# A change to a kernel

A Trainium2 kernel in raw Bass. Each change is traced through the code before it is run; then its result is given, and at the end why.

## The inputs

From the reference program:

~~~python
kernel_name = 'mk_macaron_d2_jaxref_r8_f7df9a'
~~~

The reference program's inputs, by name, type and shape:

~~~text
L0_attn_x: float32 [2, 1024, 256]
L0_attn_ln1_g: float32 [256]
L0_attn_ln1_b: float32 [256]
L0_attn_ln2_g: float32 [256]
L0_attn_ln2_b: float32 [256]
L0_attn_tm_decay: float32 [256]
L0_attn_tm_first: float32 [256]
L0_attn_tm_mk: float32 [1, 1, 256]
L0_attn_tm_mv: float32 [1, 1, 256]
L0_attn_tm_mr: float32 [1, 1, 256]
L0_attn_Wk: float32 [256, 256]
L0_attn_Wv: float32 [256, 256]
L0_attn_Wr: float32 [256, 256]
L0_attn_Wo: float32 [256, 256]
L0_attn_cm_mk: float32 [1, 1, 256]
L0_attn_cm_mr: float32 [1, 1, 256]
L0_attn_Wkey: float32 [1024, 256]
L0_attn_Wval: float32 [256, 1024]
L0_attn_Wcr: float32 [256, 256]
L0_ffn_gate_w: float32 [256, 8]
L0_ffn_w_gate: float32 [8, 256, 176]
L0_ffn_w_up: float32 [8, 256, 176]
L0_ffn_w_down: float32 [8, 176, 256]
L0_ffn_sw_gate: float32 [256, 352]
L0_ffn_sw_up: float32 [256, 352]
L0_ffn_sw_down: float32 [352, 256]
L1_attn_W_in: float32 [768, 256]
L1_attn_b_in: float32 [768]
L1_attn_W_out: float32 [256, 256]
L1_attn_b_out: float32 [256]
L1_ffn_gate_w: float32 [256, 32]
L1_ffn_wg: float32 [32, 256, 96]
L1_ffn_wu: float32 [32, 256, 96]
L1_ffn_wd: float32 [32, 96, 256]
L1_ffn_sg: float32 [256, 192]
L1_ffn_su: float32 [256, 192]
L1_ffn_sd: float32 [192, 256]
~~~

## The kernel

This version passes the check below. Parts that the changes do not touch are left out, as marked.

~~~python
import math
from contextlib import ExitStack
import concourse.bass as bass
from concourse import mybir
F32 = mybir.dt.float32
F32R = mybir.dt.float32r
I32 = mybir.dt.int32
ACT = mybir.ActivationFunctionType
ALU = mybir.AluOpType
AX = mybir.AxisListType
P = 128
D = 256
KD = D // P
BATCH, SEQ = 2, 1024
NTOK = BATCH * SEQ
BT = 512
NB = NTOK // BT
NT = BT // P
TT = NTOK // P
ST = SEQ // P
EPS = 1e-5
BIG = 16384.0
ROUND = 8388608.0
# ... lines 24 to 29 stand in the diff
    def __init__(self, experts, top, width, parts):
        self.E, self.K, self.H, self.parts = experts, top, width, parts
        self.part = width // parts
        self.down_at = 2 * KD * width
        self.EW = self.down_at + parts * D
        self.TILES = (NTOK * top + experts * (P - 1)) // P
        self.PAIRS = -(-self.TILES // 2)
        self.ROWS = 2 * self.PAIRS * P
        self.NG = NT * top
        fewer = lambda k: top - 1 - k if top > 2 else 0
        pages = lambda t, k: top * (t + 1) + experts * (P - 1) // P - fewer(k)
        self.early = [[-(-pages(t, k) // 2) for k in range(top)] for t in range(TT)]
        assert self.early[-1][-1] == self.PAIRS
    def tiles_in(self, i):
        return min(2, self.TILES - 2 * i)
LY = [Layer(8, 2, 176, 2), Layer(32, 6, 96, 1)]
LAYER = [LY[0], LY[0], LY[1], LY[1]]
PAIR0 = [0, LY[0].PAIRS, 2 * LY[0].PAIRS, 2 * LY[0].PAIRS + LY[1].PAIRS]
GATHER0 = [0, NB * LY[0].NG, 2 * NB * LY[0].NG, 2 * NB * LY[0].NG + NB * LY[1].NG]
SH0, SH1 = 3, 2
CW0 = 3 * D
H1 = LY[1].H
EWS = 4 * H1 + D
HID = 8
SQW = KD * D
VEC = ["ln1_g", "ln1_b", "ln2_g", "ln2_b", "tm_first", "tm_mk", "tm_mv", "tm_mr", "cm_mk", "cm_mr"]
VCOL = {n: KD * i for i, n in enumerate(VEC)}
NV = KD * len(VEC)
SETS = ["k1", "k1p", "k2", "q1", "q1p", "ss", "q2", "rn", "v1", "v2"]
WCOL = {"k1": 0, "k1p": 1, "k2": 2, "q1": 3, "q1p": 4, "q2": 5, "v1": 6, "v2": 7}
TAKEN = {"k1": 1, "k1p": 2, "q1": 3, "q1p": 4, "rn": 5, "v1": 6, "v2": 7}
class Chunk:
    def __init__(self, i, kind, f, b, c, n, bank, group, prods):
        self.i, self.kind, self.f, self.b, self.c, self.bank, self.group = i, kind, f, b, c, bank, group
        self.first, self.last = c == 0, c == n - 1
        self.prods = prods
        self.H = H1 if kind in ("s1", "s3") else P
def chunk_table():
    table, runs, group, prods = [], {}, [0], [0]
    def add(key, kind, f, b, n, banks):
        first = len(table)
        for c in range(n):
            if kind != "c":
                prods[0] += 1
            table.append(Chunk(len(table), kind, f, b, c, n, banks[c % len(banks)], group[0], prods[0]))
        runs[key] = (table[first:], group[0])
        group[0] += 1
    for b, banks in enumerate(((2, 2, 6), (2, 6, 2), (6, 2, 6), (2, 6, 2))):
        add(("s", 0, b), "s0", 0, b, SH0, banks)
    for b in range(NB):
        add(("c", b), "c", None, b, HID, (2, 3))
    for b, banks in enumerate(((2, 2, 2), (2, 6, 2), (6, 2, 6), (2, 6, 2))):
        add(("s", 1, b), "s0", 1, b, SH0, banks)
    for f in (2, 3):
        for b in range(NB):
            add(("s", f, b), ("s1", "s3")[f - 2], f, b, SH1, (2,) if f == 2 else (2, 6))
    return table, runs
CH, RUN = chunk_table()
GROUP = {key: g for key, (_, g) in RUN.items()}
def stage_chunks(s):
    return RUN["c", s - 2][0] if 2 <= s < 2 + NB else []
STAGES = 2 + NB
DRAIN = [ch for b in range(NB) for ch in RUN["s", 1, b][0]]
def program(nc, x_in, w0s, w0e, wsq, wa0, w1, wsh1, win, wout, gate0, gate1, vecs, rope, bcol, brow, ident_in, tri_in, cvec_in, xd, yd, out):
    place = [32 * -(-nc.sbuf_base // 32)]
    def sb(name, shape, dt, at=None):
        size = 4
        for n in shape[1:]:
            size *= n
        if at is None:
            at = place[0]
            place[0] += 32 * -(-size // 32)
        return nc.alloc_sbuf_tensor_at(name, shape, dt, offset=at)
    def area(at):
        upto = [at]
        def inside(name, shape, dt):
            n = 4 * math.prod(shape[1:])
            at = upto[0]
            upto[0] += 32 * -(-n // 32)
            return sb(name, shape, dt, at)
        return inside, upto
    with ExitStack() as ctx:
        def sem(name):
            return ctx.enter_context(nc.semaphore(name))
# ... lines 114 to 150 left out
        xnt = sb("xnt", [P, TT, D], F32)
# ... lines 152 to 218 left out
        BCOL = inside("BCOL", [P, 8], F32)
        BROW = inside("BROW", [P, D], F32)
        XF = inside("XF", [P, 2, KD, BT], F32)
        assert upto[0] <= tb_at
        qt_at = upto[0]
        QT = inside("QT", [P, 2, KD, BT], F32)
        KB = inside("KB", [P, 2, KD, BT], F32)
        SQ = inside("SQ", [P, KD, BT], F32)
        TA = inside("TA", [P, BT], F32)
        TB = inside("TB", [P, BT], F32)
        RN = inside("RN", [P, NT], F32)
        xh31_at = upto[0]
        XH[3, 1] = inside("XH3_1", [P, 2, KD, BT], F32R)
        assert upto[0] <= tb_end, (upto[0], tb_end)
        X32 = G[:, 0:4, :].rearrange("p (k a) d -> p k (a d)", k=KD)
        inside, upto = area(r1_at)
        S1 = inside("S1", [P, 2, BT], F32)
        HL1 = inside("HL1", [P, 2, 2, BT], F32R)
        stage1 = inside("stage1", [P, SH1, EWS], F32)
        early_ring = [inside(f"XHe{i}", [P, 2, KD, BT], F32R) for i in range(2)]
        for b in range(NB):
            XH[2, b] = early_ring[b % 2]
        assert upto[0] <= tb_at
        XH[3, 0] = ring
        E1 = LY[1].E
        inside, upto = area(ring_at)
        WDH = inside("WDH", [P, E1, D], F32R)
        XH[3, 2] = inside("XH3_2", [P, 2, KD, BT], F32R)
        XH[3, 3] = inside("XH3_3", [P, 2, KD, BT], F32R)
        S3 = inside("S3", [P, 2, BT], F32)
        HL3 = inside("HL3", [P, 2, 2, BT], F32R)
        assert upto[0] <= xh31_at
        WDF = sb("WDF", [P, E1, LY[1].EW], F32R, w_at)
        WDL = WDF[:, :, LY[1].down_at:]
        WDR = WE[:, :].rearrange("p (e n) -> p e n", e=E1)[:, :, LY[1].down_at:]
        hTp = sb("hTp", [P, 2, 2, 2, P], F32R, ht_at)
        emap2 = sb("emap2", [1, P], I32, base_at)
        ps = ctx.enter_context(nc.psum_tensor("ps", [P, 8, BT], F32))
        YB, A_BANK, B_BANK = 0, 4, 6
        ROUTE, TURN2 = 4, 5
        TX, TGU, THT, TY = 0, 1, 3, 7
        def twofold(f, q):
            return f >= 2
        def norm_bank(n):
            return A_BANK if n + 3 >= NB else B_BANK
        def freed(f, q):
            return max(q - 1, PAIR0[f]) if twofold(f, q) else q
        def up_bank(f, q):
            return A_BANK if twofold(f, q) and q % 2 else TGU
        def down_bank(f, q):
            if f < 2:
                return TY
            return A_BANK + 1 if twofold(f, q) and q % 2 else 3
        S_of = {"s0": S0, "c": S0, "s1": S1, "s3": S3}
        HL_of = {"s0": HL0, "c": HL0, "s1": HL1, "s3": HL3}
        def halves(ch):
            if ch.kind == "s0":
                at = lambda part, a, n: W0S[:, (2 * ch.c + part) * CW0 + a:(2 * ch.c + part) * CW0 + a + n]
                return ([[at(p, k * P, P) for p in range(2)] for k in range(KD)],
                        [[at(p, D + k * P, P) for p in range(2)] for k in range(KD)],
                        [at(p, 2 * D, D) for p in range(2)])
            if ch.kind in ("s1", "s3"):
                at = lambda part, a, n, h=P: WS1[0:h, (2 * ch.c + part) * EWS + a:(2 * ch.c + part) * EWS + a + n]
                return ([[at(p, k * H1, H1) for p in range(2)] for k in range(KD)],
                        [[at(p, (2 + k) * H1, H1) for p in range(2)] for k in range(KD)],
                        [at(p, 4 * H1, D, H1) for p in range(2)])
            at = lambda part, a, n: WH[:, (2 * ch.c + part) * SQW + a:(2 * ch.c + part) * SQW + a + n]
            return ([[at(p, k * P, P) for p in range(2)] for k in range(KD)], None, [at(p, D, D) for p in range(2)])
        def square(i, k, a, n):
            return WSQ[:, i * SQW + k * D + a:i * SQW + k * D + a + n]
        WK, WV, WR, WO, WCR = range(5)
        def col(name, k):
            return vec[:, VCOL[name] + k:VCOL[name] + k + 1]
        def tiles_of(b):
            return slice(b * NT, (b + 1) * NT)
        consts_in, consts_ready, raw_in = sem("consts_in"), sem("consts_ready"), sem("raw_in")
        x_landed = [sem(f"x_landed{b}") for b in range(NB)]
        raw_landed = [sem(f"raw_landed{i}") for i in range(SH0)]
        wa_in, x_split = sem("wa_in"), sem("x_split")
        hi_split, w_ready = sem("hi_split"), sem("w_ready")
# ... lines 299 to 305 stand in the diff
            def __init__(self, name, parts=("hi", "lo")):
                self.var, self.inv, self.scale = sem(name + "_var"), sem(name + "_inv"), sem(name + "_scale")
                self.rows, self.turned = sem(name + "_rows"), sem(name + "_turned")
                if "hi" in parts:
                    self.hi = sem(name + "_hi")
                if "lo" in parts:
                    self.lo = sem(name + "_lo")
        F_NORM = [NormSems(f"nf{f}") for f in range(4)]
        T1_NORM, T2_NORM, AT_NORM = NormSems("nt1", ()), NormSems("nt2"), NormSems("nat", ("hi",))
        class RouteSems:
            def __init__(self):
                self.logits = sem("rt_logits")
                self.zed = sem("rt_zed")
                self.score = sem("rt_score")
                self.mask = sem("rt_mask")
                self.ranked = sem("rt_ranked")
                self.slots = sem("rt_slots")
                self.ecol = sem("rt_ecol")
                self.erow = sem("rt_erow")
                self.emap = sem("rt_emap")
                self.wt = sem("rt_wt")
        class ChunkSems:
            def __init__(self):
                self.gu = sem("ck_gu")
                self.silu = sem("ck_silu")
                self.prod = sem("ck_prod")
                self.hi = sem("ck_hi")
                self.lo = sem("ck_lo")
                self.down = sem("ck_down")
                self.sum = sem("ck_sum")
        class TileSems:
            def __init__(self):
                self.turned = sem("tl_turned")
                self.xT = sem("tl_xT")
                self.gu = sem("tl_gu")
                self.silu = sem("tl_silu")
                self.hid = sem("tl_hid")
                self.hturned = sem("tl_hturned")
                self.hT = sem("tl_hT")
                self.hlo = sem("tl_hlo")
                self.down = sem("tl_down")
                self.y = sem("tl_y")
                self.landed = [sem(f"tl_landed{i}") for i in range(X_RING)]
                self.sent = [sem(f"tl_sent{i}") for i in range(Y_RING)]
        class Mix0Sems:
            def __init__(self):
                self.aff1 = sem("a0_aff1")
                self.aff2 = sem("a0_aff2")
                self.dl1 = sem("a0_dl1")
                self.dl2 = sem("a0_dl2")
                self.mk = sem("a0_mk")
                self.mr = sem("a0_mr")
                self.mv = sem("a0_mv")
                self.pk = sem("a0_pk")
                self.pr = sem("a0_pr")
                self.pv = sem("a0_pv")
                self.po = sem("a0_po")
                self.kw = sem("a0_kw")
                self.sg = sem("a0_sg")
                self.narg = sem("a0_narg")
                self.ex = sem("a0_ex")
                self.wm = sem("a0_wm")
                self.xa = sem("a0_xa")
                self.ckm = sem("a0_ckm")
                self.crm = sem("a0_crm")
                self.psr = sem("a0_psr")
                self.sr = sem("a0_sr")
                self.xx = sem("a0_xx")
                self.edge = [sem("a0_edge1"), sem("a0_edge2")]
        class AttnSems:
            def __init__(self):
                self.made = sem("at_made")
                self.taken = sem("at_taken")
                self.krot = sem("at_krot")
                self.k2 = sem("at_k2")
                self.squares = sem("at_squares")
                self.std = sem("at_std")
                self.qrot = sem("at_qrot")
                self.q2 = sem("at_q2")
                self.wo = sem("at_wo")
                self.y = sem("at_y")
                self.add = sem("at_add")
                self.rn = sem("at_rn")
            def used(self, eng, s, n):
                g, name = 2 * s + n // len(SETS), SETS[n % len(SETS)]
                if name in TAKEN:
                    eng.wait_ge(self.taken, len(TAKEN) * g + TAKEN[name])
                else:
                    eng.wait_ge({"k2": self.k2, "q2": self.q2, "ss": self.std}[name], g + 1)
            def ready(self, eng, g, name):
                eng.wait_ge(self.made, len(SETS) * g + SETS.index(name) + 1)
        RT, CK, TL, A0, A1 = RouteSems(), ChunkSems(), TileSems(), Mix0Sems(), AttnSems()
        pieces = [(w0s[c], W0S, 2 * c * CW0, CW0) for c in range(SH0)] + [(wa0[h], WH, 2 * h * SQW, SQW) for h in range(HID)]
        SPLIT0, SPLIT1 = SH0, SH0 + HID
        SPLIT2 = SPLIT1 + SH1
        def pairs_of(dram):
            return dram.rearrange("(n a p) d -> n p a d", a=2, p=P)
# ... lines 403 to 408 stand in the diff
        @block.sync
        def _(sp):
            for dst, src in ((ident, ident_in), (vec, vecs), (cvec, cvec_in)):
                sp.dma_start(dst[:], src).then_inc(consts_in, 16)
            x_blocks = x_in.rearrange("(b a p) d -> b p a d", b=NB, p=P)
            for b in range(NB):
                sp.dma_start(XT[:, tiles_of(b), :], x_blocks[b]).then_inc(x_landed[b], 16)
                if b == 0:
                    sp.dma_start(rest[:, 0, 0:KD * 8], gate0).then_inc(raw_in, 16)
                    sp.dma_start(val[:, 0:2, :].rearrange("p a e -> p (a e)"), gate1).then_inc(raw_in, 16)
                    sp.dma_start(val[:, 2:6, :].rearrange("p a e -> p (a e)"), tri_in).then_inc(raw_in, 16)
            for i in range(SPLIT0):
                src, _, _, n = pieces[i]
                sp.dma_start(stage[:, i, 0:n], src).then_inc(raw_landed[i], 16)
            rows, left = NTOK, LY[0].ROWS
            while left:
                n = min(rows, left)
                sp.dma_start(xd[0][LY[0].ROWS - left:LY[0].ROWS - left + n], x_in[0:n]).then_inc(filled[0], 16)
                left -= n
            sp.dma_start(W0E[:], w0e).then_inc(w0e_in, 16)
            for i in range(SPLIT0, SPLIT1):
                sp.dma_start(raw_wa[i - SPLIT0][:, :], pieces[i][0]).then_inc(wa_in, 16)
            sp.dma_start(WSQ[:], wsq).then_inc(wsq_in, 16)
            def tiles(f, between=None):
                ly = LAYER[f]
                q0, q1 = PAIR0[f], PAIR0[f] + ly.PAIRS
                behind = 6 if f < 2 else 7
                def send(q):
# ... lines 437 to 443 stand in the diff
                        sp.wait_ge(TL.turned, q - X_RING + 1)
                    m = ly.tiles_in(i)
                    sp.dma_start(xd_in[:, q % X_RING, 0:m], pairs_of(xd[f // 2])[i][:, 0:m]).then_inc(TL.landed[q % X_RING], 16)
                    if between:
                        between(i)
                    if i >= behind:
                        send(q - behind)
                for q in range(q1 - behind, q1):
                    send(q)
            sp.wait_ge(w_ready, SPLIT0)
            tiles(0)
            sp.wait_ge(g_used, GATHER0[1])
            for r in range(LY[1].ROWS // NTOK):
                sp.dma_start(xd[1][r * NTOK:(r + 1) * NTOK], x_in).then_inc(filled[1], 16)
            sp.wait_ge(CK.gu, RUN["c", 3][0][-1].i + 1)
            sp.wait_ge(CK.gu, RUN["s", 1, 1][0][-1].i + 1)
            sp.wait_ge(F_NORM[1].lo, 2)
            sp.wait_ge(RT.logits, 4 + 2)
            sp.wait_ge(A0.crm, NB)
            sp.dma_start(W0E[:], w0e).then_inc(w0e_in, 16)
            sp.wait_ge(CK.sum, GROUP["c", 3] + 1)
            def next_weights(i):
                if i == 1:
                    sp.wait_ge(CK.sum, GROUP["s", 1, 3] + 1)
                    sp.wait_ge(RT.logits, 4 + 4)
                if i % 2 == 1 and i < 17:
                    g = i // 2
                    n = 4 * LY[1].EW
                    sp.dma_start(WE[:, g * n:(g + 1) * n], w1[g]).then_inc(w1_in, 16)
            tiles(1, next_weights)
            sp.wait_ge(TL.y, PAIR0[2])
            for c in range(SH1):
                sp.dma_start(stage1[:, c, :], wsh1[c]).then_inc(sh1_in, 16)
            def attention_weights(i):
                if i == 3:
                    sp.wait_ge(CK.sum, GROUP["s", 2, 3] + 1)
                    for dst, src in ((WIN, win), (COS, rope[0]), (SIN, rope[1]), (WOUT, wout), (BCOL, bcol), (BROW, brow)):
                        sp.dma_start(dst[:], src).then_inc(att_in, 16)
            sp.wait_ge(F_NORM[2].lo, NB)
            tiles(2, attention_weights)
            sp.wait_ge(CK.sum, GROUP["s", 3, 3] + 1)
            tiles(3)
            for t in range(TT):
                sp.wait_ge(g_used, GATHER0[3] + (t + 1) * LY[1].K)
                sp.dma_start(out[t * P:(t + 1) * P], XT[:, t, :]).then_inc(out_sent, 16)
            sp.wait_ge(out_sent, 16 * TT)
        @block.gpsimd
        def _(pool):
            def split(i, raw, dst, start, n):
                nc.gpsimd.tensor_scalar(dst[:, start:start + n], raw, 1.0, 0.0, ALU.mult, ALU.add).then_inc(hi_split, 1)
                pool.wait_ge(hi_split, i + 1)
                nc.gpsimd.tensor_tensor(dst[:, start + n:start + 2 * n], raw, dst[:, start:start + n].bitcast(F32),
                                        ALU.subtract).then_inc(w_ready, 1)
            def shared_weights(i):
                _, dst, start, n = pieces[i]
                pool.wait_ge(raw_landed[i], 16)
                split(i, stage[:, i, 0:n], dst, start, n)
            def power(out_, in_, n):
                return nc.gpsimd.tensor_tensor(out_, in_, minus_half[:, :].broadcast_to([P, n]), ALU.pow)
            def inverse(norm, b):
                pool.wait_ge(norm.var, b + 1)
                power(rs[:, 1, tiles_of(b)], rs[:, 0, tiles_of(b)], NT).then_inc(norm.inv, 1)
            def inverse_lead(b):
                pool.wait_ge(T1_NORM.var, b + 1)
                power(lead[:, 2:4, :].rearrange("p a t -> p (a t)"), lead[:, 0:2, :].rearrange("p a t -> p (a t)"),
                      2 * NT).then_inc(T1_NORM.inv, 1)
            def scatter_tile(f, t):
                ly = LAYER[f]
                b = t // NT
                if t == 0 and f % 2 == 0:
                    pool.wait_ge(filled[f // 2], 16 * (-(-ly.ROWS // NTOK)))
                if t % NT == 0:
# ... lines 516 to 523 stand in the diff
            def gather(f, t):
                ly = LAYER[f]
                for m in range(t * ly.K, (t + 1) * ly.K):
                    _, k, n = gather_of(f, m)
                    if k == 0 or ly.early[t][k] > ly.early[t][k - 1]:
                        sent_upto(pool, PAIR0[f] + ly.early[t][k])
                    if n >= G_RING:
                        pool.wait_ge(g_used, n - G_RING + 1)
                    nc.gpsimd.indirect_dma_start(G[:, n % G_RING, :], None, yd[f // 2][0:min(ly.early[t][k] * 2, ly.TILES) * P, :],
                                                 bass.IndirectOffsetOnAxis(ap=slot_of[:, t, k:k + 1], axis=0)).then_inc(g_landed[n % G_RING], 16)
            pool.wait_ge(consts_ready, 1)
            inverse(F_NORM[0], 0)
            inverse(F_NORM[0], 1)
            shared_weights(0)
            inverse(F_NORM[0], 2)
            shared_weights(1)
            inverse(F_NORM[0], 3)
            shared_weights(2)
            for b in range(NB):
                scatter(0, b)
            pool.wait_ge(wa_in, 16 * HID)
            for i in range(SPLIT0, SPLIT1):
                _, dst, start, n = pieces[i]
                split(i, raw_wa[i - SPLIT0][:, :], dst, start, n)
            pool.wait_ge(w_ready, SPLIT1)
            def difference(b, which, done):
                nc.gpsimd.tensor_tensor(Dl[:, :, :], Hb[which][:, :, 1:BT + 1], Hb[which][:, :, 0:BT], ALU.subtract).then_inc(done, 1)
            for t in range(TT):
                gather(0, t)
                if t == 4:
                    inverse_lead(0)
                if t == 7:
                    pool.wait_ge(A0.aff1, 1)
                    difference(0, 0, A0.dl1)
                if t == 9:
                    inverse_lead(1)
            for s in range(1, STAGES):
                b1, b2, n, r = s, s - 1, s - 3, s - 4
                if 0 <= b2 < NB:
                    inverse(T2_NORM, b2)
                if 0 <= b1 < NB:
                    pool.wait_ge(A0.aff1, b1 + 1)
                    if b1 >= 2:
                        pool.wait_ge(A0.crm, b1 - 1)
                    difference(b1, 0, A0.dl1)
                if 0 <= n < NB:
                    inverse(F_NORM[1], n)
                if 0 <= b2 < NB:
                    pool.wait_ge(A0.aff2, b2 + 1)
                    if b1 < NB:
                        pool.wait_ge(A0.mv, b1 + 1)
                    else:
                        pool.wait_ge(A0.crm, b2)
                    difference(b2, 1, A0.dl2)
                    pool.wait_ge(T2_NORM.rows, NT * (b2 + 1))
                    pool.wait_ge(A0.xa, b2 + 1)
                    nc.gpsimd.tensor_tensor(XT[:, tiles_of(b2), :], XT[:, tiles_of(b2), :], XA[:, b2 % 2], ALU.add).then_inc(A0.xx, 1)
                if b1 + 1 < NB:
                    inverse_lead(b1 + 1)
                if 0 <= r < NB:
                    scatter(1, r)
            inverse(F_NORM[1], NB - 1)
            for b in range(STAGES - 4, NB):
                scatter(1, b)
            for t in range(10):
                gather(1, t)
                if t in (3, 7):
                    inverse(F_NORM[2], t // NT)
            scatter_tile(2, 0)
            gather(1, 10)
            scatter_tile(2, 1)
            gather(1, 11)
            gather(1, 12)
            scatter_tile(2, 2)
            for t in range(13, TT):
                gather(1, t)
            for t in range(3, TT):
                scatter_tile(2, t)
            for t in range(TT):
                gather(2, t)
# ... lines 604 to 610 left out
        def _(pe):
# ... lines 612 to 627 left out
            def rank(f, b, bank):
                E = LAYER[f].E
# ... lines 630 to 800 left out
            def first_prepare():
                chunks = [ch for b in range(NB) for ch in RUN["s", 0, b][0]]
                def turned(b):
                    if b:
                        pe.wait_ge(F_NORM[0].hi, b)
                    turn(F_NORM[0], b, xnt, B_BANK)
                def first_logits(b):
# ... lines 808 to 810 left out
                    E = LY[0].E
# ... lines 812 to 848 left out
            def route_turn(b):
                if b:
                    pe.wait_ge(RT.score, NB * 2 + b)
                turn(F_NORM[2], b, xnt, TURN2)
            def route_logits(b):
                pe.wait_ge(F_NORM[2].hi, b + 1)
                E = LY[1].E
# ... lines 856 to 897 left out
            def lead_in(i):
                if i == 15:
                    pe.wait_ge(wsq_in, 16)
                    turn(T1_NORM, 0, xnt, A_BANK)
# ... lines 902 to 911 left out
            def mixing():
# ... lines 913 to 919 left out
                for s in range(1, STAGES):
# ... lines 921 to 923 left out
                    for j in range(max(8, len(chunks))):
                        if j < len(chunks):
                            step(chunks[j])
                        if j == 0 and t1:
                            pe.wait_ge(A0.xa, b1)
                            turn(T1_NORM, b1, xnt, A_BANK)
                        if j == 1 and t2:
                            if b2 > 0:
                                pe.wait_ge(A0.sr, b2)
                            turn(T2_NORM, b2, xnt, B_BANK)
# ... lines 934 to 939 left out
                        if j == 5 and nn:
# ... lines 941 to 948 left out
                            turn(F_NORM[1], n, xnt, norm_bank(n))
# ... lines 950 to 970 left out
                for d, ch in enumerate(DRAIN):
# ... lines 972 to 979 left out
                    if d == 3:
                        turn(F_NORM[1], NB - 1, xnt, A_BANK)
# ... lines 982 to 1026 left out
            def logits_of(b):
                pe.wait_ge(F_NORM[3].hi, b + 1)
                E = LY[1].E
# ... lines 1030 to 1035 left out
            def next_turn(b):
                if b:
                    pe.wait_ge(F_NORM[3].lo, b)
                turn(F_NORM[3], b, xnt, B_BANK)
# ... lines 1040 to 1043 left out
            def first_turns(i):
                if i == 44:
                    turn(AT_NORM, 0, xnt, B_BANK)
                if i == 55:
                    pe.wait_ge(AT_NORM.hi, 1)
                    turn(AT_NORM, 1, xnt, B_BANK)
            def window():
# ... lines 1051 to 1053 left out
                turn(AT_NORM, 2, xnt, B_BANK)
# ... lines 1055 to 1066 left out
                turn(AT_NORM, 3, xnt, B_BANK)
# ... lines 1068 to 1101 left out
        def _(act):
# ... lines 1103 to 1106 left out
            def rows(norm, b, src):
                act.wait_ge(norm.scale, b + 1)
                for a in range(NT):
                    t = b * NT + a
                    fn(xnt[:, t, :], src[:, a, :], ACT.Identity, bias=rs[:, 2, t:t + 1], scale=rs[:, 1, t:t + 1]).then_inc(norm.rows, 1)
# ... lines 1112 to 1114 left out
            def score(f, b, bank):
                E = LAYER[f].E
# ... lines 1117 to 1280 left out
            def lead_rows(b, first=0, end=NT):
# ... lines 1282 to 1284 left out
                for a in range(first, end):
                    t = b * NT + a
                    fn(XA[:, b % 2, a, :], XT[:, t, :], ACT.Identity, bias=lead[:, 4, a:a + 1], scale=lead[:, 2, a:a + 1])
                    fn(xnt[:, t, :], XT[:, t, :], ACT.Identity, bias=lead[:, 5, a:a + 1], scale=lead[:, 3, a:a + 1]).then_inc(T1_NORM.rows, 1)
# ... lines 1289 to 1467 left out
        def _(dve):
# ... lines 1469 to 1516 left out
            def zed(f, b, bank):
                E = LAYER[f].E
# ... lines 1519 to 1523 left out
            def chosen(f, b):
                ly = LAYER[f]
                E, K, W8 = ly.E, ly.K, ly.E + 8
# ... lines 1527 to 1535 left out
                else:
                    st.do(nc.vector.tensor_reduce(tot[:, 0, tiles_of(b)], t8[:, :, 0:K], AX.X, ALU.add))
                    st.sync()
                    st.do(ts(tot[:, 0, tiles_of(b)], tot[:, 0, tiles_of(b)], 1e-20, None, ALU.add))
                st.do(nc.vector.memset(t8[:, :, K:8], -1.0))
# ... lines 1541 to 1563 left out
            def slots(f, b, bank):
                ly = LAYER[f]
                E = ly.E
# ... lines 1567 to 1644 left out
            def weights(f, b):
                for k in range(0, LAYER[f].K, 2):
                    weight_pair(f, b, k)
            def weight_pair(f, b, k):
                ly = LAYER[f]
                E, K = ly.E, ly.K
# ... lines 1651 to 1659 left out
                if k + 2 == K:
                    stt(wt[:, tiles_of(b), 0:K], wt[:, tiles_of(b), 0:K], 0.5, tot[:, 1, tiles_of(b)].unsqueeze(2).broadcast_to([P, NT, K]),
# ... lines 1662 to 1693 left out
            def gathered(f, m):
                t, k, n = gather_of(f, m)
                if m % LAYER[f].NG == 0:
# ... lines 1697 to 1702 left out
            def gathered_all(f, first=0, end=None):
                for m in range(first, NB * LAYER[f].NG if end is None else end):
                    gathered(f, m)
            def tiles(f, per_pair, after, beside=None, ahead=None, between=None):
# ... lines 1707 to 1732 left out
                for q in range(q0, q1):
# ... lines 1734 to 1745 left out
                    rounds = ly.K // 2
# ... lines 1747 to 1749 left out
                    for _ in range(per_pair):
                        m = done[0]
                        if m < NB * ly.NG and q - q0 >= ly.early[m // ly.K][m % ly.K] + after:
# ... lines 1753 to 1814 left out
            def route_stats(b):
                dve.wait_ge(g_used, GATHER0[1] + (b + 1) * LY[0].NG)
# ... lines 1817 to 1833 left out
            def prepare2(first):
                NG = LY[0].NG
                assert first == 3 * NG
# ... lines 1837 to 1840 left out
                gathered_all(1, first + 4, 4 * NG - 2)
                route_slots(2)
                gathered_all(1, 4 * NG - 2)
# ... lines 1844 to 1892 left out
            def lead_in(i):
                if i == 11:
                    dve.wait_ge(g_used, GATHER0[0] + LY[0].NG)
# ... lines 1896 to 1901 left out
                if i == 17:
                    dve.wait_ge(g_used, GATHER0[0] + 2 * LY[0].NG)
# ... lines 1904 to 1909 left out
            def lead_out(m):
                last = GATHER0[1] - LY[0].K
# ... lines 1912 to 2000 left out
            def residual(b):
                dve.wait_ge(AT_NORM.rows, NT * (b + 1))
                st.do(tt(XT[:, tiles_of(b), :], XT[:, tiles_of(b), :], xnt[:, tiles_of(b), :], ALU.add))
# ... lines 2004 to 2046 left out
            def first_turns(i):
                NG = LY[1].NG
                if i in (35, 47, 59):
                    b = (i - 35) // 12
                    dve.wait_ge(g_used, GATHER0[2] + (b + 1) * NG)
# ... lines 2052 to 2065 left out
            def window(first):
                f = 3
                NG = LY[1].NG
# ... lines 2069 to 2079 left out
                gathers(4 * NG - m[0])
# ... lines 2081 to 2083 left out
                dve.wait_ge(g_used, GATHER0[2] + 4 * NG)
# ... lines 2085 to 2150 left out
            dve.wait_ge(g_used, GATHER0[1])
# ... lines 2152 to 2165 left out
def expert_table(gate, up, down, ly):
    import numpy as np
    E, H = ly.E, ly.H
# ... lines 2169 to 2222 left out
~~~

## The check

Each version is built for the chip and then run in the instruction-level simulator with its race detector on. The run must end, and the outputs must be finite and agree with the reference within bounds. A version can fail by a data race, a semaphore race, a deadlock, NaN or inf, wrong values, a read of memory that it has not written, or a refusal by the build. The simulator fills memory that was never written with NaN and refuses most reads of bytes that still belong to an earlier tile. The race detector takes semaphore waits and drains, with what follows from them, as order. Queue order serves between TensorE's matmuls and transposes, except in the row-tile case below; on another engine it does not order a compute instruction's write after an earlier compute instruction's read, whatever the distance. It also counts as data races, when nothing orders them, two engines on one PSUM bank and 32-partition quadrant, reads included; two matmuls from different row tiles of one tiling mode into one bank and quadrant; and two Pool instructions in which different Q7 cores both read or both write the same 16 partitions, the cores being counted from each operand's start partition. A wait on an engine's compute instruction covers its earlier compute instructions. Most reads of SBUF or PSUM bytes last written under another tensor's name are refused, padding included.

## Change 1, to the kernel above

~~~diff
--- before.py
+++ after.py
@@ -24,6 +24,7 @@
 FAR = 4194304.0
 X_RING, Y_RING, G_RING = 4, 3, 8
 LAG = 2
+IN_FLIGHT = 4
 PARTS0 = 0
 HALVED0 = 0
 class Layer:
@@ -299,7 +300,7 @@
         ew_hi, ew_lo = sem("ew_hi"), sem("ew_lo")
         w0e_in, wsq_in, w1_in, sh1_in, att_in = sem("w0e_in"), sem("wsq_in"), sem("w1_in"), sem("sh1_in"), sem("att_in")
         filled = [sem("filled0"), sem("filled1")]
-        scattered = [sem(f"scattered{f}") for f in range(4)]
+        scattered = [sem(f"scattered{i}") for i in range(IN_FLIGHT)]
         g_landed = [sem(f"g_landed{i}") for i in range(G_RING)]
         g_used, out_sent, dv = sem("g_used"), sem("out_sent"), sem("dv")
         class NormSems:
@@ -403,6 +404,9 @@
         def sent_upto(eng, n):
             for i in range(Y_RING):
                 eng.wait_ge(TL.sent[i], 16 * len(range(i, n, Y_RING)))
+        def scattered_upto(eng, n):
+            for i in range(IN_FLIGHT):
+                eng.wait_ge(scattered[i], 16 * len(range(i, n, IN_FLIGHT)))
         def gather_of(f, m):
             return m // LAYER[f].K, m % LAYER[f].K, GATHER0[f] + m
         block = ctx.enter_context(nc.Block())
@@ -437,7 +441,7 @@
                     sp.wait_ge(TL.y, q + 1)
                     m = ly.tiles_in(q - q0)
                     sp.dma_start(pairs_of(yd[f // 2])[q - q0][:, 0:m], yo[:, q % Y_RING, 0:m]).then_inc(TL.sent[q % Y_RING], 16)
-                sp.wait_ge(scattered[f], 16 * NB * ly.NG)
+                scattered_upto(sp, GATHER0[f] + NB * ly.NG)
                 for i in range(ly.PAIRS):
                     q = PAIR0[f] + i
                     if i >= X_RING:
@@ -516,8 +520,11 @@
                     pool.wait_ge(RT.slots, NB * f + b + 1)
                     pool.wait_ge(F_NORM[f].rows, NT * (b + 1))
                 for k in range(ly.K):
+                    n = GATHER0[f] + t * ly.K + k
+                    if n >= IN_FLIGHT:
+                        pool.wait_ge(scattered[n % IN_FLIGHT], 16 * (n // IN_FLIGHT))
                     nc.gpsimd.indirect_dma_start(xd[f // 2][:, :], bass.IndirectOffsetOnAxis(ap=slot_of[:, t, k:k + 1], axis=0),
-                                                 xnt[:, t, :], None).then_inc(scattered[f], 16)
+                                                 xnt[:, t, :], None).then_inc(scattered[n % IN_FLIGHT], 16)
             def scatter(f, b):
                 for t in range(b * NT, (b + 1) * NT):
                     scatter_tile(f, t)
~~~

### Trace

1. Hunks, in order.
 - Hunk 1 adds the constant `IN_FLIGHT = 4`.
 - Hunk 2 replaces the semaphores `scattered{f}`, one per layer pass f, by `scattered{i}` for i in 0..3. The list still has four entries, with another meaning of the index.
 - Hunk 3 adds the helper `scattered_upto(eng, n)`, which waits on all four.
 - Hunk 4 changes the SP wait at the head of `tiles(f)` from one wait on `scattered[f]` to `scattered_upto(sp, GATHER0[f] + NB * ly.NG)`.
 - Hunk 5 numbers each scatter DMA with `n`, makes Pool wait for scatter n-4 before scatter n is issued, and moves the increment to `scattered[n % IN_FLIGHT]`. The touched buffers are `xnt` (read), `slot_of` (read) and `xd` in DRAM (written). None is moved or resized.

2. Names and scope. `IN_FLIGHT` stands at module level beside `X_RING`, and every use is inside `program`. The printed lines give no other meaning to it.
 In `scatter_tile`, `n` is assigned, so it is local to that function. The Pool body also uses `n` for `_, dst, start, n = pieces[i]` and for `n = s - 3` in the stage loop. Does the new assignment disturb `if 0 <= n < NB: inverse(F_NORM[1], n)`? It does not: there is no `nonlocal`, so the stage loop's `n` keeps its value. `scatter_tile(2, 0)` and `scatter(1, r)` therefore leave the outer value alone.

3. The numbering. `NG = NT * top`, with NT = 512/128 = 4: LY[0].NG = 8 and LY[1].NG = 24. NB = 2048/512 = 4.
 `GATHER0 = [0, 32, 64, 160]`, and the last pass ends at 160 + 96 = 256.
 Inside a pass, `n = GATHER0[f] + t * ly.K + k` with TT = 16. For f = 0, K = 2, n runs 0..31. For f = 1 it runs 32..63. For f = 2, K = 6, it runs 64..159, and for f = 3, 160..255. There is no gap and no repeat across passes, so one running ring over four semaphores is well defined.

4. Is the issue order the order of n? Pass 0: `for b in range(NB): scatter(0, b)`, giving t = 0..15 in order.
 Pass 1: the loop runs s = 1..5, as STAGES = 6, with r = s - 4. So r = 0 at s = 4 and r = 1 at s = 5. Then `for b in range(STAGES - 4, NB)` gives b = 2, 3. The order is 0, 1, 2, 3.
 Pass 2: `scatter_tile(2, 0)`, `scatter_tile(2, 1)`, `scatter_tile(2, 2)`, then `for t in range(3, TT)`. That is in order as well, with gathers of pass 1 between them; gathers use `g_landed`, not `scattered`.
 Pass 3 is issued in lines left out (604 to 610), so its order cannot be read here.

5. The Pool wait by hand. n = 0..3: no wait, each DMA raises its own semaphore to 16.
 n = 4: `wait_ge(scattered[0], 16 * 1)`, which scatter 0 alone supplies. n = 5 waits for 16 on `scattered[1]`, supplied by scatter 1.
 n = 32, the first of pass 1: `wait_ge(scattered[0], 128)`. Earlier members of the slot are 0, 4, ..., 28, eight DMAs, 8 × 16 = 128.
 n = 100: slot 0, wait 16 × 25 = 400; members 0..96 in steps of 4 are 25 DMAs, 400.
 n = 255: slot 3, wait 16 × 63 = 1008; members 3..251 are 63 DMAs, 1008. The final count is 1024 per semaphore, below the 1536 that one pass of 96 DMAs put on `scattered[2]` before the change.
 Each wait asks for exactly what was already issued, never for a DMA later in the queue, so Pool cannot wait for itself.

6. Could a wait be met by the wrong increments? The Trainium skill, in its DMA page, warns that two DMAs in flight on one semaphore can fill each other's count, and that each in-flight slot wants its own semaphore. Here a slot's DMA n is issued only after the slot's count has reached 16 × (n // 4), so at most one DMA per semaphore is in flight. An intermediate target of 16 × j then can only be met by the first j DMAs of the slot. This is the form the page asks for.

7. The SP wait. f = 0: `scattered_upto(sp, 32)` asks 16 × len(range(i, 32, 4)) = 128 on each of the four. f = 1: n = 64, 256 each. f = 2: n = 160, 640 each. f = 3: n = 256, 1024 each.
 Each covers every scatter of the pass: the 32 DMAs of pass 0 are 8 per slot. Does it cover as much as the old `16 * NB * ly.NG` on `scattered[f]`? The old total for pass 2 was 96 DMAs; the new difference from 256 to 640 is 24 per slot, 96 in all. It also takes in the earlier passes, so the load `sp.dma_start(xd_in...)` keeps its order after every write of `xd[f // 2]`.
 Could a scatter of the next pass push a count over the target early? By step 6 it cannot be issued on that slot until the target is reached.

8. Deadlock through the new Pool stops. Pool now stalls inside `scatter_tile` until scatter n-4 has landed. What does scatter n-4 need? Its DMA has already been issued with its operands ready: `RT.slots` and `F_NORM[f].rows` were waited for, and `filled` when t = 0 and f is even. Nothing from PE, ACT, DVE or a later Pool instruction is required for it to finish. At s = 4, `scatter(1, 0)` delays later Pool work such as `inverse(T2_NORM, ...)`, but only by DMA time. Between `scatter_tile(2, 0)` and `gather(1, 10)` the same holds.

9. Races on the buffers. The source `xnt[:, t, :]` and the destination `xd[f // 2]` are the same as before; the change adds waits on Pool and a wait at least as strong on SP. Overwrites of `xnt` by later `rows` rested on chains through SP's wait, `TL.landed`, the tiles, `yd`, the gathers and `g_used`; that first link still covers all scatters of the pass. No printed order was removed except the old wait, which step 7 shows replaced.
 Are there other readers of `scattered`? The printed code has the definition, the SP wait and the increment, all three converted. Whether a left-out line still names `scattered[f]` cannot be read, and is not assumed.

10. Legality. The new instructions are `wait_ge` on Pool and SP, of the kind already used in `gather` and `send`. The list `range(IN_FLIGHT)` makes four semaphores as before, so the hardware total is unchanged. No memory is added.

11. Weighing. No printed step gives a fault. The riskiest new access is SP's first load of `xd` in `tiles(f)` after scatters counted on shared ring semaphores; it is closed by `eng.wait_ge(scattered[i], 16 * len(range(i, n, IN_FLIGHT)))` together with Pool's `16 * (n // IN_FLIGHT)`, which leaves one DMA per semaphore in flight. What remains open is the issue order of pass 3 in left-out lines, and whether a left-out line still names `scattered[f]`. The forecast is that the version passes.

Verdict before the run: it passes the check (chance of passing: 95 in 100).

### Result

The version passed the check. It also gave the right result on a Trainium2 chip.

## Why change 1 passed

A near version failed with a semaphore race:

~~~text
SemaphoreRace: Pool (I-966) waits for semaphore $123 scattered0 >= 16, which can be met by Pool (I-954) (incremented it to 16) and also by Pool (I-963) (incremented it to 64): on hardware the wait may pass after either.
~~~

From that version to this one:

~~~diff
--- before.py
+++ after.py
@@ -301,5 +301,5 @@
         w0e_in, wsq_in, w1_in, sh1_in, att_in = sem("w0e_in"), sem("wsq_in"), sem("w1_in"), sem("sh1_in"), sem("att_in")
         filled = [sem("filled0"), sem("filled1")]
-        scattered = [sem(f"scattered{f}") for f in range(4)]
+        scattered = [sem(f"scattered{i}") for i in range(IN_FLIGHT)]
         g_landed = [sem(f"g_landed{i}") for i in range(G_RING)]
         g_used, out_sent, dv = sem("g_used"), sem("out_sent"), sem("dv")
@@ -405,4 +405,7 @@
             for i in range(Y_RING):
                 eng.wait_ge(TL.sent[i], 16 * len(range(i, n, Y_RING)))
+        def scattered_upto(eng, n):
+            for i in range(IN_FLIGHT):
+                eng.wait_ge(scattered[i], 16 * len(range(i, n, IN_FLIGHT)))
         def gather_of(f, m):
             return m // LAYER[f].K, m % LAYER[f].K, GATHER0[f] + m
@@ -439,5 +442,5 @@
                     m = ly.tiles_in(q - q0)
                     sp.dma_start(pairs_of(yd[f // 2])[q - q0][:, 0:m], yo[:, q % Y_RING, 0:m]).then_inc(TL.sent[q % Y_RING], 16)
-                sp.wait_ge(scattered[f], 16 * NB * ly.NG)
+                scattered_upto(sp, GATHER0[f] + NB * ly.NG)
                 for i in range(ly.PAIRS):
                     q = PAIR0[f] + i
@@ -518,9 +521,9 @@
                     pool.wait_ge(F_NORM[f].rows, NT * (b + 1))
                 for k in range(ly.K):
-                    m = t * ly.K + k
-                    if m >= IN_FLIGHT:
-                        pool.wait_ge(scattered[f], 16 * (m - IN_FLIGHT + 1))
+                    n = GATHER0[f] + t * ly.K + k
+                    if n >= IN_FLIGHT:
+                        pool.wait_ge(scattered[n % IN_FLIGHT], 16 * (n // IN_FLIGHT))
                     nc.gpsimd.indirect_dma_start(xd[f // 2][:, :], bass.IndirectOffsetOnAxis(ap=slot_of[:, t, k:k + 1], axis=0),
-                                                 xnt[:, t, :], None).then_inc(scattered[f], 16)
+                                                 xnt[:, t, :], None).then_inc(scattered[n % IN_FLIGHT], 16)
             def scatter(f, b):
                 for t in range(b * NT, (b + 1) * NT):
~~~

The easiest place to break is Pool's new wait before each scatter. A DMA issued from Pool posts one +1 from each of 16 engines, and the Trainium skill's DMA page states that two DMAs in flight on one semaphore can fill each other's count: one semaphore per in-flight slot. That rule decides the case, and the message agrees.

The near version kept one semaphore per pass and waited `pool.wait_ge(scattered[f], 16 * (m - IN_FLIGHT + 1))`. At m = 4 that is 16 on `scattered0` with scatters 0 to 3 in flight. Any of them can supply it: the message names I-954 (count 16) and I-963 (count 64, so likely the fourth scatter), against the wait I-966.

Here the increment goes to `scattered[n % IN_FLIGHT]` after `16 * (n // IN_FLIGHT)` on that semaphore. Scatter 4 waits on slot 0, where only scatter 0 has been issued, so each slot has at most one DMA in flight and each target one set of suppliers.

SP follows with `scattered_upto(sp, GATHER0[f] + NB * ly.NG)`: 128, 256, 640 and 1024 per slot. The kernel before the change had one semaphore per pass as well, but only the printed wait for the pass's full total, which no subset of its DMAs can reach.

The trace in hindsight. The forecast was right. Step 6 decided it: a slot's next DMA is issued only after its count is complete, so one DMA per semaphore is in flight; step 7 closed the SP side.

Step 8 is false where "`scatter(1, 0)` delays later Pool work such as `inverse(T2_NORM, ...)`": it runs at the end of s = 4, and at s = 5 b2 = 4 fails `0 <= b2 < NB`. The delayed work at s = 5 is `inverse(F_NORM[1], 2)` and `scatter(1, 1)`. Its no-deadlock finding stands.

Steps 4 and 9 left pass 3's issue order and any unseen use of `scattered` open; the pass settles for the simulator that neither broke this version, and the chip gave the right result.

To carry over. When a limit on DMAs in flight is added by waiting for partial counts, check that each increment the wait does not count is ordered after the wait or after the increments it counts; at most one DMA in flight per semaphore gives that, and so does a wait for the total of all DMAs issued on it.
